# A change to a kernel

A Trainium2 kernel in raw Bass. Each change is traced through the code before it is run; then its result is given, and at the end why.

## The inputs

From the reference program:

~~~python
kernel_name = 'mk_adaln_ffn_d1_seqx_r8_d5fad7'
~~~

The reference program's inputs, by name, type and shape:

~~~text
x: float32 [16, 128, 128]
cond_64: float32 [16, 64]
mask_BxS_bf1: bool [16, 128]
L0_cond_g_norm: float32 [128]
L0_cond_Wq: float32 [128, 1024]
L0_cond_Wkv: float32 [128, 128]
L0_cond_q_scale: float32 [64]
L0_cond_k_scale: float32 [64]
L0_cond_null_attn_bias: float32 [16]
L0_cond_w0: float32 [1, 128]
L0_cond_b0: float32 [128]
L0_cond_g0: float32 [128]
L0_cond_w1: float32 [128, 128]
L0_cond_b1: float32 [128]
L0_cond_g1: float32 [128]
L0_cond_w2: float32 [128, 16]
L0_cond_b2: float32 [16]
L0_cond_Wout: float32 [1024, 128]
L0_cond_g_out: float32 [128]
L0_ffn_sg: float32 [352, 128]
L0_ffn_su: float32 [352, 128]
L0_ffn_sd: float32 [128, 352]
L0_ffn_rg: float32 [7, 352, 128]
L0_ffn_ru: float32 [7, 352, 128]
L0_ffn_rd: float32 [7, 128, 352]
L0_ffn_wr: float32 [7, 128]
L0_ffn_rb: float32 [7]
~~~

## The kernel

This version passes the check below. Parts that the changes do not touch are left out, as marked.

~~~python
from contextlib import ExitStack
import concourse.bass as bass
from concourse import mybir
ALU = mybir.AluOpType
ACT = mybir.ActivationFunctionType
AX_X = mybir.AxisListType.X
F32 = mybir.dt.float32
F32R = mybir.dt.float32r
I32 = mybir.dt.int32
U32 = mybir.dt.uint32
P = 128
# ... lines 12 to 18 stand in the diff
def adaln_ffn_kernel(nc: bass.Bass, x, cond, mask, g_norm, wq, wkv, q_scale, k_scale, null_bias, w0, b0, g0,
                     w1, b1, g1, w2, b2, wout, g_out, shared_gate, shared_up, shared_down, routed_gate, routed_up, routed_down, router_w, router_bias, out):
    NB, S, D = x.shape
    H = null_bias.shape[0]
    DH = cond.shape[1]
    HD = H * DH
    NE, I, _ = routed_gate.shape
# ... lines 26 to 44 stand in the diff
    E = NE + 1
    EARLY, LATE = range(4), range(4, NE + 1)
    TOP = 2
    ROUTED = (TOP * NB * S + NE * (P - 1)) // P
# ... lines 49 to 54 left out
    with ctx:
        def sb(name, shape, dt=F32):
            return ctx.enter_context(nc.sbuf_tensor(name, shape, dt))
        def sem(name):
            return ctx.enter_context(nc.semaphore(name))
        def shared(tile, at, *shape, parts=P):
            n = 1
            for k in shape:
                n *= k
            dims = " ".join(f"d{k}" for k in range(len(shape)))
            return tile[0:parts, at:at + n].rearrange(f"p ({dims}) -> p {dims}", **{f"d{k}": v for k, v in enumerate(shape)})
        bank = [ctx.enter_context(nc.psum_tensor(f"bank{i}", [P, 512], F32)) for i in range(8)]
# ... lines 67 to 72 left out
        xnT = sb("xnT", [P, NB * S])
        wq_sb = sb("wq_sb", [P, HD])
        wkv_sb = sb("wkv_sb", [P, 2 * DH])
        wo_sb = sb("wo_sb", [P, QT, D])
        gcol = sb("gcol", [P, 1])
        kq = sb("kq", [P, 3])
# ... lines 79 to 86 stand in the diff
        biasm = shared(biasm_space, 0, 2, H, KEYS)
        kdup = shared(biasm_space, 0, NB + 1, 2, DH)
        madd = sb("madd", [P, NB, KEYS])
        b2r = sb("b2r", [P, H])
# ... lines 91 to 99 left out
        qT = shared(q_space, 0, 2, QT * P)
# ... lines 101 to 104 left out
        sq = sb("sq", [P, QT * P])
# ... lines 106 to 108 left out
        rn = sb("rn", [P, 2, H])
        norm_in = sb("norm_in", [P, 2, 32])
        p_space = sb("p_space", [P, 2 * H * KEYS])
# ... lines 112 to 125 stand in the diff
        graw = tuple(shared(tile, at, 2, ICH, D, parts=IC) for tile, at in ((oT_space, 0), (oT_space, GRAW), (o_space, 2 * DRAW)))
        draw = tuple(shared(tile, at, DRAW) for tile, at in ((o_space, 0), (o_space, DRAW), (oT_space, 2 * GRAW)))
# ... lines 128 to 134 stand in the diff
        YT = xnT
        yh = sb("yh", [P, 2, P], F32R)
        yl = sb("yl", [P, 2, P], F32R)
        act_sb = shared(sq, 0, 2, I)
# ... lines 139 to 165 left out
        before = shared(q_space, 2 * P, P)
# ... lines 167 to 176 left out
        gor = sb("gor", [P, D])
        dma_x = [sem(f"dma_x{g}") for g in range(NB // 4)]
        dma_wq, dma_scales, dma_mask, dma_mlp0, dma_mlp, dma_rows, dma_null, dma_wo = (sem(n) for n in (
            "dma_wq", "dma_scales", "dma_mask", "dma_mlp0", "dma_mlp", "dma_rows", "dma_null", "dma_wo"))
# ... lines 181 to 197 stand in the diff
        sums_kept, sums_turned = sem("sums_kept"), sem("sums_turned")
        (rows_filled, rows_sent, sort_consts, load_made, ranks_made, table_made, row_index_made, send0_made, send1_made,
         tile_turned, dest_kept) = (sem(n) for n in (
             "rows_filled rows_sent sort_consts load_made ranks_made table_made row_index_made send0_made send1_made "
             "tile_turned dest_kept").split())
        rows_loaded = [sem(f"rows_loaded{m}") for m in range(RING)]
        result_sent = [sem(f"result_sent{m}") for m in range(RING)]
        result_loaded = [sem(f"result_loaded{g}") for g in range(NB // 4)]
        (mlp_normed, mlp_active, mlp_turned, mlp_kept, mlp_made, hrev_made, w_scaled, x_centred, x_squared, x_normed,
         x_turned, xT_kept, kv_made, k_kept, v_kept, kq_made, nullb_made, k_squared, k_normed, k_turned, kT_kept, kT_odd_kept, y_centred, y_squared, y_normed,
         y_turned, yT_kept, router_turned, router_kept, logits_made, gap_made, gap_exped) = (sem(n) for n in (
# ... lines 209 to 212 left out
        def spread(ap, n):
            return ap.unsqueeze(2).to_broadcast([ap.shape[0], ap.shape[1], n])
# ... lines 215 to 229 stand in the diff
                     "shared" if u - k < NB else "routed")
            for u in range(RING):
                single(u)
            with eng.Fori(0, NB // RING - 1) as i:
# ... lines 234 to 307 left out
        def _(pool):
            done = 0
            def own(ins):
                nonlocal done
                done += 1
                ins.then_inc(pool_step, 1)
                pool.wait_ge(pool_step, done)
            own(nc.gpsimd.memset(ident[:, :], 0.0))
            nc.gpsimd.affine_select(out=ident[:, :], in_=ident[:, :], compare_op=ALU.not_equal, fill=1.0, base=0,
                                    pattern=[[-1, P]], channel_multiplier=1).then_inc(const_made, 1)
            own(nc.gpsimd.memset(hsel[:, :, :], 1.0))
            own(nc.gpsimd.affine_select(out=hsel[:, :, :], in_=hsel[:, :, :], compare_op=ALU.is_ge, fill=0.0, base=0,
                                        pattern=[[2 * DH, QT // GROUPS], [-DH, P // GROUPS]], channel_multiplier=1))
            nc.gpsimd.affine_select(out=hsel[:, :, :], in_=hsel[:, :, :], compare_op=ALU.is_ge, fill=0.0, base=DH - 1,
                                    pattern=[[-2 * DH, QT // GROUPS], [DH, P // GROUPS]], channel_multiplier=-1).then_inc(const_made, 1)
            nc.gpsimd.iota(pos[:, :], pattern=[[0, 1]], base=P - 1, channel_multiplier=-1,
# ... lines 324 to 339 stand in the diff
            nc.gpsimd.iota(dest[:, :, :], pattern=[[NB * S, TOP], [S, NB]], base=0, channel_multiplier=1).then_inc(const_made, 1)
            nc.gpsimd.memset(row_index[:, :, :], 0).then_inc(const_made, 1)
            nc.gpsimd.memset(dest_ring[:, :], 0).then_inc(const_made, 1)
            nc.gpsimd.memset(tile_expert[:, :], 1).then_inc(const_made, 1)
            pool.wait_ge(dma_wq, 48)
            nc.gpsimd.tensor_scalar(wkv_sb[:, :], wkv_sb[:, :], gcol[:, 0:1], None, ALU.mult).then_inc(w_scaled, 1)
            nc.gpsimd.tensor_scalar(wq_sb[:, :], wq_sb[:, :], gcol[:, 0:1], None, ALU.mult).then_inc(w_scaled, 1)
            pool.wait_ge(w_scaled, 2)
            pool.wait_ge(dma_mask, 16)
            nc.gpsimd.tensor_scalar(madd[:, :, 0:S], mask_u8[:, :, :], 1.0, -NEG, ALU.subtract, ALU.mult).then_inc(mask_made, 1)
            def split_expert(e):
                for k in range(2):
                    pool.wait_ge(expert_kept, 2 * e + k + 1)
                    nc.gpsimd.tensor_copy(GH[:, e, k, :], whole[e % 2][:, k, :]).then_inc(expert_split, 1)
                    pool.wait_ge(expert_split, 4 * e + 2 * k + 1)
                    nc.gpsimd.tensor_tensor(GL[:, e, k, :], whole[e % 2][:, k, :], GH[:, e, k, :].bitcast(F32), ALU.subtract).then_inc(expert_split, 1)
# ... lines 356 to 391 stand in the diff
            nc.gpsimd.memset(run_up[:, :, :, :], 0.0).then_inc(sort_consts, 1)
            nc.gpsimd.memset(tiles_up[:, :, :], 0.0).then_inc(sort_consts, 1)
            pool.wait_ge(sort_consts, 3)
            nc.gpsimd.affine_select(out=before[:, :], in_=ones[:, :], compare_op=ALU.is_gt, fill=0.0, base=0,
                                    pattern=[[1, P]], channel_multiplier=-1).then_inc(sort_consts, 1)
            pool.wait_ge(sort_consts, 4)
            pool.wait_ge(y_normed, 2)
            nc.gpsimd.tensor_copy(send[0][:, :, 0:D], y_sb[:, :, :]).then_inc(send0_made, 1)
            pool.wait_ge(rows_filled, 16)
            pool.wait_ge(row_index_made, 1)
# ... lines 402 to 407 stand in the diff
            def send_result(r, m):
                pool.wait_ge(down_kept, r + (NB + 1))
                nc.gpsimd.indirect_dma_start(
                    out=result_dram[:, :], out_offset=bass.IndirectOffsetOnAxis(ap=dest_ring[:, m:m + 1], axis=0),
# ... lines 412 to 417 left out
        def keep_expert(act, e):
            for k in range(2):
                act.wait_ge(expert_turned, 3 * e + k + 1)
# ... lines 421 to 430 left out
        def _(act):
# ... lines 432 to 438 left out
            act.dma_start(mask_u8[:, :, :], bass.AP(mask.tensor, 0, [[0, P], [S, NB], [1, S]])).then_inc(dma_mask, 16)
            act.wait_ge(mlp_normed, 1)
            nc.scalar.activation(hA[:, :], hA[:, :], ACT.Silu).then_inc(mlp_active, 1)
            for g in range(NB // 4):
# ... lines 443 to 450 stand in the diff
            act.dma_start(router_sb[:, :], router_w).then_inc(dma_rows, 16)
            act.dma_start(wo_sb[:, :, :], wout.rearrange("(t p) n -> p t n", p=P)).then_inc(dma_wo, 16)
            keep_expert(act, 0)
            for g in range(NB // 4):
                act.wait_ge(x_turned, g + 1)
                nc.scalar.activation(xnT[:, g * 512:(g + 1) * 512], bank[g % 4][:, :], ACT.Copy).then_inc(xT_kept, 1)
# ... lines 457 to 463 stand in the diff
            act.wait_ge(dma_scales, 16 * SCALE_DMAS)
# ... lines 465 to 470 stand in the diff
                for k in range(2):
                    rows = slice(k * DH, (k + 1) * DH)
                    last = nc.scalar.activation(KB[rows, 4 * g:4 * g + 4, k, 0:S],
# ... lines 474 to 476 left out
            def square_y(k):
                b = slice(0, Y_FIRST) if k == 0 else slice(Y_FIRST, NB)
                act.wait_ge(y_centred, k + 1)
                nc.scalar.activation(y_squares[:, b, :], y_sb[:, b, :], ACT.Square).then_inc(y_squared, 1)
            def step(t, p, on):
                q = 1 - p
                def keep_q(c):
                    if on(0):
# ... lines 485 to 510 stand in the diff
                        act.wait_ge(p_turned, n + 1)
                        need(act, mixed, n - 1)
                        nc.scalar.activation(pT[:, c % 2, :], bank[turned_bank(t, c)][:, :], ACT.Copy).then_inc(p_kept, 1)
                def keep_sums():
# ... lines 515 to 543 stand in the diff
                if g == Y_FIRST // 4:
                    square_y(1)
                act.wait_ge(y_turned, g + 1)
                nc.scalar.activation(YT[:, g * 512:(g + 1) * 512], bank[g % 4][:, :], ACT.Copy).then_inc(yT_kept, 1)
            act.wait_ge(y_normed, 2)
            nc.scalar.activation(send[1][:, :, 0:D], y_sb[:, :, :], ACT.Copy).then_inc(send1_made, 1)
            act.wait_ge(gap_made, 1)
            nc.scalar.activation(share[:, 1, :], share[:, 3, :], ACT.Exp).then_inc(gap_exped, 1)
            def step(u, m, lap, kind):
                if kind(3):
                    n = u - 3
                    act.wait_ge(h_turned, n + 1)
                    need(act, down_made, n - 1)
                    nc.scalar.activation(hT[:, (m - 3) % 2, :], bank[4 + (m - 3) % 2][0:IC, 0:ICH * P],
                                         ACT.Copy).then_inc(hT_kept, 1)
                if kind(0):
                    need(act, up_made, u - 1)
                    if kind(0) == "shared":
                        src = YT[:, bass.ds(u * P, P)]
                    else:
                        act.wait_ge(tile_turned, u - (NB - 1))
                        src = bank[6][:, 0:P]
                    nc.scalar.activation(yh[:, m % 2, :], src, ACT.Copy).then_inc(yh_made, 1)
                if kind(1):
                    n = u - 1
                    act.wait_ge(gate_made, n + 1)
                    need(act, h_made, n - 1)
                    nc.scalar.activation(act_sb[:, (m - 1) % 2, :], bank[2 * ((m - 1) % 2)][:, 0:I], ACT.Silu).then_inc(silu_made, 1)
# ... lines 572 to 574 left out
        def _(dve):
            done = 0
            def own(ins):
                nonlocal done
                done += 1
# ... lines 580 to 587 stand in the diff
                    last = nc.vector.scalar_tensor_tensor(y, tmp, 1.5, y, ALU.add, ALU.mult)
# ... lines 589 to 591 left out
            def layer_norm_small(g):
# ... lines 593 to 597 left out
                nc.vector.tensor_tensor(hA[:, :], hA[:, :], mlp_r[:, g, :], ALU.mult).then_inc(mlp_normed, 1)
# ... lines 599 to 625 left out
            for g in range(NB // 4):
                dve.wait_ge(kv_made, g + 1)
                kv = bank[g % 4][:, :].rearrange("p (b n) -> p b n", b=4)
# ... lines 629 to 648 left out
            for g in range(0, NB // 4, 2):
                dve.wait_ge(k_turned, g + 1)
                for k in range(2):
                    rows = slice(k * DH, (k + 1) * DH)
# ... lines 653 to 657 left out
            for k in range(2):
                rows = slice(k * DH, (k + 1) * DH)
# ... lines 660 to 685 left out
            def gain_y(k):
                b = y_part(k)
                nc.vector.tensor_tensor(y_sb[:, b, :], y_sb[:, b, :], gor[:, :].unsqueeze(1).to_broadcast([P, b.stop - b.start, D]),
                                        ALU.mult).then_inc(y_normed, 1)
            def step(t, p, on):
                q = 1 - p
                def scores(c):
                    if on(1):
                        n = NCH * (t - 1) + c
                        dve.wait_ge(scored, n + 1)
                        dve.wait_ge(biasm_made, n + 1)
# ... lines 697 to 704 stand in the diff
                            last = nc.vector.scalar_tensor_tensor(Pb[:, q, h, :], src, rn[:, q, h:h + 1],
# ... lines 706 to 744 stand in the diff
                        def link(ins):
# ... lines 746 to 750 left out
                        sums = bank[7][:, P:2 * P].rearrange("p (j m) -> p j m", j=GROUPS)[:, :, 0:H // GROUPS]
                        link(nc.vector.tensor_scalar(norm_in[:, 0, 0:H].rearrange("p (i j r) -> p i j r", j=GROUPS, r=2),
# ... lines 753 to 776 stand in the diff
            nc.vector.tensor_copy(router_wT[:, 0:NE], bank[4][:, 0:NE]).then_inc(router_kept, 1)
# ... lines 778 to 780 left out
            for k in range(TOP):
                nc.vector.tensor_copy(send[k][:, :, DEST_AT].bitcast(I32), dest[:, k, :]).then_inc((send0_made, send1_made)[k], 1)
# ... lines 783 to 837 left out
            def step(u, m, lap, kind):
                if kind(0):
                    if kind(0) == "routed":
                        r = u - NB
                        dve.wait_ge(rows_loaded[m], 16 * (lap - NB // RING + 1))
                        src = bank[6][:, 0:P]
                    else:
                        src = YT[:, bass.ds(u * P, P)]
                    dve.wait_ge(yh_made, u + 1)
                    nc.vector.tensor_tensor(yl[:, m % 2, :], src, yh[:, m % 2, :].bitcast(F32), ALU.subtract).then_inc(yl_made, 1)
                    if kind(0) == "routed":
                        nc.vector.tensor_copy(share_of[:, bass.ds(r, 1)], rows_in[:, m, SHARE_AT:DEST_AT])
                        nc.vector.tensor_copy(dest_of[:, bass.ds(r, 1)], rows_in[:, m, DEST_AT:ROW].bitcast(U32)).then_inc(dest_kept, 1)
                if kind(1):
                    n, q = u - 1, (m - 1) % 2
                    dve.wait_ge(silu_made, n + 1)
                    dve.wait_ge(up_made, n + 1)
                    need(dve, h_turned, n - 1)
                    up = bank[2 * q + 1][:, 0:I]
                    if kind(1) == "shared":
                        ins = nc.vector.tensor_tensor(h_sb[:, q, 0:I], act_sb[:, q, :], up, ALU.mult)
                    else:
                        dve.wait_ge(dest_kept, n - NB + 1)
                        ins = nc.vector.scalar_tensor_tensor(h_sb[:, q, 0:I], act_sb[:, q, :], share_of[:, bass.ds(n - NB, 1)],
                                                             up, ALU.mult, ALU.mult)
                    ins.then_inc(h_made, 1)
                if kind(3):
                    n, q = u - 3, (m - 3) % RING
                    dve.wait_ge(down_made, n + 1)
                    if kind(3) == "shared":
                        xb = xs[:, bass.ds(n, 1), :].rearrange("p a d -> p (a d)")
                        nc.vector.tensor_tensor(xb, bank[7][:, 0:D], xb, ALU.add).then_inc(down_kept, 1)
                    else:
                        lap_n = lap - (1 if m < 3 else 0)
                        need(dve, result_sent[q], 16 * (lap_n - NB // RING))
                        nc.vector.tensor_copy(result[:, q, :], bank[7][:, 0:D])
                        nc.vector.tensor_copy(dest_ring[:, q:q + 1], dest_of[:, bass.ds(n - NB, 1)]).then_inc(down_kept, 1)
# ... lines 875 to 882 left out
        def _(pe):
            def turn(out, in_):
                n = in_.shape[0]
                return nc.tensor.transpose(out, in_, ident[0:n, 0:n])
            def mm(out, a, b, start, stop):
                return nc.tensor.matmul(out, a, b, start=start, stop=stop, skip_group_check=True)
# ... lines 889 to 932 left out
            pe.wait_ge(mlp_kept, 3)
# ... lines 934 to 939 stand in the diff
                    pe.wait_ge(k_normed, b // 4 + 1)
                if b == NB:
                    pe.wait_ge(kT_kept, 1)
                last = turn(bank[b // 4 % 4][:, (b % 4) * P:(b % 4 + 1) * P], kdup[:, b, :, :].rearrange("p a d -> p (a d)"))
                if b % 4 == 3 or b == NB:
# ... lines 945 to 993 stand in the diff
                        if at == 5:
                            need(pe, p_kept, n)
                        for k in range(HC):
                            last = turn(bank[at][:, k * P:(k + 1) * P], Pb[:, p, c * HC + k, 0:S])
                        last.then_inc(p_turned, 1)
                def mix(c):
# ... lines 1000 to 1029 stand in the diff
                                      sq[:, k * P:(k + 1) * P], i == 0, k >= QT - GROUPS)
                        last.then_inc(sumsq_made, 1)
                def turn_sums():
# ... lines 1033 to 1066 stand in the diff
                mix(0)
                turn_p(1)
# ... lines 1069 to 1071 left out
                turn_p(2)
                sum_squares()
# ... lines 1074 to 1083 stand in the diff
                pe.wait_ge(y_normed, 1 if batches.start == 0 else 2)
                for b in batches:
                    last = turn(bank[b // 4][:, (b % 4) * P:(b % 4 + 1) * P], y_sb[:, b, :])
# ... lines 1087 to 1101 left out
            def step(u, m, lap, kind):
# ... lines 1103 to 1111 left out
                if kind(1):
# ... lines 1113 to 1116 left out
                    for k, made in ((0, gate_made), (1, up_made)):
                        o = bank[2 * q + k][:, 0:I]
                        high, low = (w[:, bass.ds(e, 1), k, :].rearrange("p a i -> p (a i)") for w in (GH, GL))
# ... lines 1120 to 1157 left out
    for i, (shape, dtype) in enumerate(_OUTS):
# ... lines 1159 to 1164 left out
~~~

## The check

Each version is built for the chip and then run in the instruction-level simulator with its race detector on. The run must end, and the outputs must be finite and agree with the reference within bounds. A version can fail by a data race, a semaphore race, a deadlock, NaN or inf, wrong values, a read of memory that it has not written, or a refusal by the build. The simulator fills memory that was never written with NaN and refuses most reads of bytes that still belong to an earlier tile. The race detector takes semaphore waits and drains, with what follows from them, as order. Queue order serves between TensorE's matmuls and transposes, except in the row-tile case below; on another engine it does not order a compute instruction's write after an earlier compute instruction's read, whatever the distance. It also counts as data races, when nothing orders them, two engines on one PSUM bank and 32-partition quadrant, reads included; two matmuls from different row tiles of one tiling mode into one bank and quadrant; and two Pool instructions in which different Q7 cores both read or both write the same 16 partitions, the cores being counted from each operand's start partition. A wait on an engine's compute instruction covers its earlier compute instructions. Most reads of SBUF or PSUM bytes last written under another tensor's name are refused, padding included.

## Change 1, to the kernel above

~~~diff
--- before.py
+++ after.py
@@ -12,7 +12,7 @@
 NEG = -1e30
 EPS = 1e-5
 NORM_GUARD_SQ = 1e-24
-RSQRT_MAGIC = float(0x5F3759DF)
+RSQRT_MAGIC = 0x5F3759DF
 def need(eng, sem, value):
     if not isinstance(value, int) or value > 0:
         eng.wait_ge(sem, value)
@@ -26,19 +26,16 @@
     assert S == P and D == P and 2 * DH == P
     SCALE = 8.0
     KEYS = S + 1
-    VW = DH + 1
     HC = 4
     NCH = H // HC
     QT = HD // P
     HALF = QT // 2
     GROUPS = 4
-    STAGES = 4
-    PEEL = 4
-    Y_FIRST = NB - STAGES
+    STAGES = 3
+    Y_FIRST = NB - 4
     CHAIN = 11
-    CONSTS = 21
+    CONSTS = 20
     MLP0_DMAS, MLP_DMAS, ROW_DMAS, SCALE_DMAS, EXPERT_DMAS = 3, 5, 4, 5, 5
-    NULL_ROWS = 5 * H
     ICH = 3
     IC = P
     PAIR = 2 * P
@@ -79,8 +76,10 @@
         stat = sb("stat", [P, 8, 32])
         kraw = sb("kraw", [P, NB + 1, DH])
         KB = sb("KB", [P, NB, 2, KEYS])
-        V1 = sb("V1", [P, NB, VW])
-        NV = sb("NV", [NULL_ROWS, H, VW], F32R)
+        V = sb("V", [P, NB, DH])
+        vcol = sb("vcol", [P, 1])
+        vsel = sb("vsel", [P, QT, H])
+        null_out = sb("null_out", [H, D])
         bias = sb("bias", [P, H, KEYS])
         biasm_space = sb("biasm_space", [P, 2 * H * KEYS])
         BIASM_FREE = 2 * ICH * IC + 2 * ICH * P
@@ -112,14 +111,13 @@
         Pb = shared(p_space, 0, 2, H, KEYS)
         squares = shared(p_space, 0, NB, D)
         ksq = shared(p_space, H * KEYS, NB + 1, DH)
-        null_v = shared(biasm_space, (NB + 1) * 2 * DH, H, VW, parts=NULL_ROWS)
-        mx = sb("mx", [P, 2, H])
+        low = sb("low", [P, 2, H])
+        den = sb("den", [P, 2, H])
+        inv = sb("inv", [P, 2, H])
+        ints = sb("ints", [P, 2, H], I32)
         pT = sb("pT", [P, 2, HC * P])
-        pnT = sb("pnT", [NULL_ROWS, P], F32R)
-        pn3 = sb("pn3", [P, NULL_ROWS // H, H], F32R)
-        inv_den = sb("inv_den", [P, HC])
+        pnT = sb("pnT", [H, P])
         o_space = sb("o_space", [P, 2 * HD])
-        o_sb = shared(o_space, 0, 2, HD)
         oT_space = sb("oT_space", [P, 2 * QT * P])
         oT = shared(oT_space, 0, 2, QT * P)
         GRAW, DRAW = 2 * ICH * D, ICH * IC
@@ -128,7 +126,7 @@
         y_sb = xn
         y_squares = xnT[:, :].rearrange("p (b d) -> p b d", b=NB)
         send = (shared(p_space, 0, NB, ROW), shared(biasm_space, BIASM_FREE, NB, ROW))
-        whole = (shared(p_space, H * KEYS + (NB + 1) * DH, 2, I), shared(biasm_space, (NB + 1) * 2 * DH + H * VW, 2, I))
+        whole = (shared(p_space, H * KEYS + (NB + 1) * DH, 2, I), shared(biasm_space, (NB + 1) * 2 * DH, 2, I))
         GH = sb("GH", [P, E, 2, I], F32R)
         GL = sb("GL", [P, E, 2, I], F32R)
         DT = sb("DT", [IC, E, ICH, D])
@@ -181,17 +179,15 @@
         dma_expert = [sem(f"dma_expert{i}") for i in range(len(graw))]
         bias_stored, bias_loaded, out_stored = sem("bias_stored"), sem("bias_loaded"), sem("out_stored")
         const_made, pool_step, dve_step = (sem(n) for n in ("const_made", "pool_step", "dve_step"))
-        mask_made, null_made, null_split, pn_high, pn_split = (sem(n) for n in (
-            "mask_made", "null_made", "null_split", "pn_high", "pn_split"))
+        mask_made, null_made, null_turned, null_kept = (sem(n) for n in ("mask_made", "null_made", "null_turned", "null_kept"))
         expert_turned, expert_kept, expert_split, expert_low, expert_down = (sem(n) for n in (
             "expert_turned", "expert_kept", "expert_split", "expert_low", "expert_down"))
         q_made, q_kept, q_squared, sumsq_made, rnorm_step, rnorm_made = (sem(n) for n in (
             "q_made", "q_kept", "q_squared", "sumsq_made", "rnorm_step", "rnorm_made"))
-        biasm_made, scored, biased, maxed, shifted, exped = (sem(n) for n in (
-            "biasm_made", "scored", "biased", "maxed", "shifted", "exped"))
-        p_turned, p_kept, pn_turned, pn_kept, mixed, den_made, o_kept = (sem(n) for n in (
-            "p_turned", "p_kept", "pn_turned", "pn_kept", "mixed", "den_made", "o_kept"))
-        o_turned, oT_kept, y_made, y_kept = (sem(n) for n in ("o_turned", "oT_kept", "y_made", "y_kept"))
+        biasm_made, scored, biased, maxed, exped, inv_made, p_normed = (sem(n) for n in (
+            "biasm_made", "scored", "biased", "maxed", "exped", "inv_made", "p_normed"))
+        p_turned, p_kept, pn_turned, pn_kept, mixed, oT_kept, y_made, y_kept = (sem(n) for n in (
+            "p_turned", "p_kept", "pn_turned", "pn_kept", "mixed", "oT_kept", "y_made", "y_kept"))
         yh_made, yl_made, gate_made, up_made, silu_made, h_made, h_turned, hT_kept, down_made, down_kept, fin_made = (
             sem(n) for n in ("yh_made", "yl_made", "gate_made", "up_made", "silu_made", "h_made", "h_turned",
                              "hT_kept", "down_made", "down_kept", "fin_made"))
@@ -215,15 +211,10 @@
         def row(v, n=P):
             return bass.AP(v.tensor, v.offset, [[0, n], [1, v.shape[-1]]])
         def run_steps(eng, step):
-            for t in range(PEEL):
-                step(t, t % 2, lambda k, t=t: 0 <= t - k < NB)
-            with eng.Fori(0, (NB - PEEL) // 2) as i:
-                for p in range(2):
-                    step(2 * i + (PEEL + p), p, lambda k: True)
-            for t in range(NB, NB + STAGES):
+            for t in range(NB + STAGES):
                 step(t, t % 2, lambda k, t=t: 0 <= t - k < NB)
         def turned_bank(t, c):
-            return (5, 0, 1, 2)[c] if isinstance(t, int) and t == NB + 1 else 5
+            return (5, 0, 1, 2)[c] if t == NB + 1 else 5
         def run_tiles(eng, step):
             def single(u):
                 step(u, u % RING, u // RING, lambda k: None if not 0 <= u - k < TILES else
@@ -324,16 +315,15 @@
                            allow_small_or_imprecise_dtypes=True).then_inc(const_made, 1)
             nc.gpsimd.iota(iota7[:, :], pattern=[[1, NE]], base=0, channel_multiplier=0,
                            allow_small_or_imprecise_dtypes=True).then_inc(const_made, 1)
-            nc.gpsimd.memset(V1[:, :, DH:VW], 1.0).then_inc(const_made, 1)
+            nc.gpsimd.memset(vsel[:, :, :], 0.0).then_inc(const_made, 1)
             for d in draw:
                 nc.gpsimd.memset(d[:, I:ICH * IC], 0.0).then_inc(const_made, 1)
             nc.gpsimd.memset(KB[:, :, :, :], 0.0).then_inc(const_made, 1)
             nc.gpsimd.memset(hrevT[:, P:2 * P], NEG).then_inc(const_made, 1)
             nc.gpsimd.memset(fill_row[:, 0:DEST_AT], 0.0).then_inc(const_made, 1)
             nc.gpsimd.memset(madd[:, :, S:KEYS], 0.0).then_inc(const_made, 1)
-            nc.gpsimd.memset(null_v[:, :, DH:VW], 1.0).then_inc(const_made, 1)
-            nc.gpsimd.memset(NV[:, :, :].bitcast(F32), 0.0).then_inc(const_made, 1)
-            nc.gpsimd.memset(pn3[:, :, :].bitcast(F32), 0.0).then_inc(const_made, 1)
+            nc.gpsimd.memset(ints[:, 0, :], 1).then_inc(const_made, 1)
+            nc.gpsimd.memset(ints[:, 1, :], RSQRT_MAGIC).then_inc(const_made, 1)
             nc.gpsimd.memset(fill_row[:, DEST_AT:ROW].bitcast(I32), NOWHERE).then_inc(const_made, 1)
             nc.gpsimd.iota(iota_tile[:, :], pattern=[[1, ROUTED]], base=0, channel_multiplier=0,
                            allow_small_or_imprecise_dtypes=True).then_inc(const_made, 1)
@@ -356,36 +346,48 @@
                     pool.wait_ge(expert_split, 4 * e + 2 * k + 2)
             pool.wait_ge(mask_made, 1)
             split_expert(0)
-            pool.wait_ge(dma_null, 16)
+            pool.wait_ge(dma_null, 32)
             pool.wait_ge(const_made, CONSTS)
-            for at in (0, 2 * H, 4 * H):
-                rows = slice(at, at + H)
-                nc.gpsimd.affine_select(out=null_v[rows, :, :], in_=null_v[rows, :, :], compare_op=ALU.is_equal, fill=0.0,
-                                        base=0, pattern=[[-1, H], [0, VW]], channel_multiplier=1).then_inc(null_made, 1)
-            pool.wait_ge(null_made, 3)
+            for r in range(2):
+                rows = slice(r * DH, (r + 1) * DH)
+                nc.gpsimd.tensor_copy(vsel[rows, :, :].rearrange("p t h -> p (t h)")[:, r::H + 2],
+                                      vcol[rows, :].to_broadcast([DH, QT])).then_inc(null_made, 1)
+            pool.wait_ge(null_made, 2)
             for e in EARLY[1:]:
                 split_expert(e)
-            for at in (0, 2 * H, 4 * H):
-                rows = slice(at, at + H)
-                nc.gpsimd.tensor_copy(NV[rows, :, :], null_v[rows, :, :]).then_inc(null_split, 1)
-            rows = slice(2 * H, 3 * H)
-            pool.wait_ge(null_split, 3)
-            nc.gpsimd.tensor_tensor(NV[rows, :, :], null_v[rows, :, :], NV[rows, :, :].bitcast(F32), ALU.subtract).then_inc(null_split, 1)
             pool.wait_ge(nullb_made, 1)
-            pool.wait_ge(null_split, 4)
             pool.wait_ge(bias_loaded, 16)
             def step(t, p, on):
-                for c in range(NCH):
-                    heads = slice(c * HC, (c + 1) * HC)
-                    if on(1):
-                        pool.wait_ge(maxed, NCH * (t - 1) + c + 1)
-                        v = Pb[:, 1 - p, heads, :]
-                        nc.gpsimd.tensor_tensor(v, v, spread(mx[:, 1 - p, heads], KEYS),
-                                                ALU.subtract).then_inc(shifted, 1)
+                def add_mask(c):
                     if on(0):
+                        heads = slice(c * HC, (c + 1) * HC)
+                        if c == 0:
+                            need(pool, biased, NCH * (t - 1))
                         nc.gpsimd.tensor_tensor(biasm[:, p, heads, :], bias[:, heads, :],
-                                                madd[:, bass.ds(t, 1), :].to_broadcast([P, HC, KEYS]),
-                                                ALU.add).then_inc(biasm_made, 1)
+                                                madd[:, t:t + 1, :].to_broadcast([P, HC, KEYS]), ALU.add).then_inc(biasm_made, 1)
+                def square_q(c):
+                    if on(0):
+                        half = slice(c * HALF * P, (c + 1) * HALF * P)
+                        pool.wait_ge(q_kept, 2 * t + c + 1)
+                        need(pool, sumsq_made, t)
+                        nc.gpsimd.tensor_tensor(sq[:, half], qT[:, p, half], qT[:, p, half], ALU.mult).then_inc(q_squared, 1)
+                def norm_p(c, back):
+                    if on(back):
+                        b = t - back
+                        pool.wait_ge(inv_made, NCH * b + c + 1)
+                        heads = slice(c * HC, (c + 1) * HC)
+                        v = Pb[:, b % 2, heads, :]
+                        nc.gpsimd.tensor_tensor(v, v, spread(inv[:, b % 2, heads], KEYS), ALU.mult).then_inc(p_normed, 1)
+                add_mask(0)
+                square_q(0)
+                norm_p(NCH - 1, 2)
+                add_mask(1)
+                square_q(1)
+                norm_p(0, 1)
+                add_mask(2)
+                norm_p(1, 1)
+                add_mask(3)
+                norm_p(2, 1)
             run_steps(pool, step)
             pool.wait_ge(y_kept, NB)
             nc.gpsimd.memset(ones[:, :], 1.0).then_inc(sort_consts, 1)
@@ -402,6 +404,7 @@
             for k, made in ((0, send0_made), (1, send1_made)):
                 pool.wait_ge(made, 3)
                 for b in range(NB):
+                    need(pool, down_kept, min((k * NB + b) // 2, NB - 3))
                     nc.gpsimd.indirect_dma_start(
                         out=sent_dram[:, :], out_offset=bass.IndirectOffsetOnAxis(ap=row_index[:, k, b:b + 1], axis=0),
                         in_=send[k][:, b, :], in_offset=None).then_inc(rows_sent, 16)
@@ -443,8 +446,8 @@
                 b = slice(4 * g, 4 * g + 4)
                 act.wait_ge(x_centred, g + 1)
                 nc.scalar.activation(squares[:, b, :], xn[:, b, :], ACT.Square).then_inc(x_squared, 1)
-            act.dma_start(null_v[:, :, 0:DH], bass.AP(cond.tensor, cond[1, :].offset,
-                                                      [[0, NULL_ROWS], [0, H], [1, DH]])).then_inc(dma_null, 16)
+            for at in (0, DH):
+                act.dma_start(vcol[at:at + DH, :], cond[1, :].rearrange("(p a) -> p a", a=1)).then_inc(dma_null, 16)
             act.dma_start(nullb[:, :], row(null_bias)).then_inc(dma_rows, 16)
             act.dma_start(gor[:, :], row(g_out)).then_inc(dma_rows, 16)
             act.dma_start(rbr[:, :], row(router_bias)).then_inc(dma_rows, 16)
@@ -457,7 +460,7 @@
             for g in range(NB // 4):
                 act.wait_ge(k_kept, g + 1)
                 kv = bank[g % 4][:, :].rearrange("p (b n) -> p b n", b=4)
-                nc.scalar.activation(V1[:, 4 * g:4 * g + 4, 0:DH], kv[:, :, DH:2 * DH], ACT.Copy).then_inc(v_kept, 1)
+                nc.scalar.activation(V[:, 4 * g:4 * g + 4, :], kv[:, :, DH:2 * DH], ACT.Copy).then_inc(v_kept, 1)
             act.wait_ge(mlp_normed, 2)
             nc.scalar.activation(hA[:, :], hA[:, :], ACT.Silu).then_inc(mlp_active, 1)
             act.wait_ge(k_kept, NB // 4)
@@ -465,6 +468,8 @@
             nc.scalar.activation(ksq[:, :, :], kraw[:, :, :], ACT.Square).then_inc(k_squared, 1)
             for e in EARLY[1:]:
                 keep_expert(act, e)
+            act.wait_ge(null_turned, 1)
+            nc.scalar.activation(null_out[:, :], bank[7][0:H, 0:D], ACT.Copy).then_inc(null_kept, 1)
             act.wait_ge(kq_made, 1)
             for g in range(1, NB // 4, 2):
                 act.wait_ge(k_turned, g + 1)
@@ -485,26 +490,27 @@
                         half = slice(c * HALF * P, (c + 1) * HALF * P)
                         act.wait_ge(q_made, 2 * t + c + 1)
                         need(act, scored, NCH * (t - 1))
+                        if t >= 2:
+                            act.wait_ge(q_squared, 2 * (t - 1))
                         nc.scalar.activation(qT[:, p, half].rearrange("p (k s) -> p k s", k=HALF),
                                              bank[4][:, :].rearrange("p (k s) -> p k s", k=HALF)[:, :, ::-1], ACT.Copy).then_inc(q_kept, 1)
-                        act.wait_ge(q_kept, 2 * t + c + 1)
-                        need(act, sumsq_made, t)
-                        if isinstance(t, int) and t == 0:
-                            act.wait_ge(mask_made, 1)
-                        nc.scalar.activation(sq[:, half], qT[:, p, half], ACT.Square).then_inc(q_squared, 1)
-                def exp(c, back=1):
+                def exp(c, back):
                     if on(back):
-                        act.wait_ge(shifted, NCH * (t - back) + c + 1)
-                        v = Pb[:, q if back == 1 else p, c * HC:(c + 1) * HC, :]
-                        nc.scalar.activation(v, v, ACT.Exp).then_inc(exped, 1)
+                        b = t - back
+                        act.wait_ge(maxed, NCH * b + c + 1)
+                        for h in range(c * HC, (c + 1) * HC):
+                            v = Pb[:, b % 2, h, :]
+                            last = nc.scalar.activation(v, v, ACT.Exp, bias=low[:, b % 2, h:h + 1],
+                                                        accum_out=den[:, b % 2, h:h + 1])
+                        last.then_inc(exped, 1)
                 def prepare(k):
-                    if isinstance(t, int) and t < 2:
+                    if t < 2:
                         keep_expert(act, LATE[2 * t + k])
                 def keep_pn():
                     if on(2):
                         act.wait_ge(pn_turned, t - 1)
-                        need(act, mixed, NCH * (t - 2))
-                        nc.scalar.activation(pnT[:, :], bank[7][0:NULL_ROWS, 0:P], ACT.Copy).then_inc(pn_kept, 1)
+                        need(act, y_made, t - 2)
+                        nc.scalar.activation(pnT[:, :], bank[4][0:H, 0:P][:, ::-1], ACT.Copy).then_inc(pn_kept, 1)
                 def keep_pT(c):
                     if on(2):
                         n = NCH * (t - 2) + c
@@ -515,29 +521,29 @@
                     if on(0):
                         act.wait_ge(sumsq_made, t + 1)
                         nc.scalar.activation(sums_sb[:, :], bank[7][:, 0:P], ACT.Copy).then_inc(sums_kept, 1)
-                def keep_oT(c):
-                    if on(3):
-                        act.wait_ge(o_turned, 2 * (t - 3) + c + 1)
+                def keep_oT(g):
+                    if on(2):
+                        act.wait_ge(mixed, NCH * (t - 2) + 2 * (g + 1))
                         need(act, y_made, t - 3)
-                        nc.scalar.activation(oT[:, q, c * HALF * P:(c + 1) * HALF * P].rearrange("p (k s) -> p k s", k=HALF),
-                                             bank[4][:, :].rearrange("p (k s) -> p k s", k=HALF)[:, :, ::-1], ACT.Copy).then_inc(oT_kept, 1)
-                exp(3, back=2)
+                        nc.scalar.activation(oT[:, p, g * HALF * P:(g + 1) * HALF * P].rearrange("p (k s) -> p k s", k=HALF),
+                                             bank[6][:, :].rearrange("p (k s) -> p k s", k=HALF)[:, :, ::-1], ACT.Copy).then_inc(oT_kept, 1)
+                exp(3, 2)
+                if t == NB + 1:
+                    square_y(0)
                 keep_q(0)
                 keep_pT(0)
-                keep_pn()
                 prepare(0)
                 keep_q(1)
                 prepare(1)
-                exp(0)
+                exp(0, 1)
                 keep_pT(1)
-                if isinstance(t, int) and t == NB + 1:
-                    square_y(0)
-                exp(1)
+                keep_oT(0)
+                exp(1, 1)
                 keep_pT(2)
                 keep_sums()
                 keep_pT(3)
-                keep_oT(0)
-                exp(2)
+                exp(2, 1)
+                keep_pn()
                 keep_oT(1)
             run_steps(act, step)
             for g in range(NB // 4):
@@ -580,8 +586,10 @@
                 ins.then_inc(dve_step, 1)
                 dve.wait_ge(dve_step, done)
             def rsqrt(y, v, tmp, own):
-                own(nc.vector.tensor_scalar(tmp.bitcast(I32), v.bitcast(I32), 1, None, ALU.logical_shift_right))
-                own(nc.vector.tensor_scalar(y.bitcast(I32), tmp.bitcast(I32), -1.0, RSQRT_MAGIC, ALU.mult, ALU.add))
+                n = v.shape[1]
+                own(nc.vector.tensor_tensor(tmp.bitcast(I32), v.bitcast(I32), ints[:, 0, 0:1].to_broadcast([P, n]),
+                                            ALU.logical_shift_right))
+                own(nc.vector.tensor_tensor(y.bitcast(I32), ints[:, 1, 0:1].to_broadcast([P, n]), tmp.bitcast(I32), ALU.subtract))
                 for k in range(3):
                     own(nc.vector.tensor_tensor(tmp, y, y, ALU.mult))
                     own(nc.vector.scalar_tensor_tensor(tmp, tmp, -0.5, v, ALU.mult, ALU.mult))
@@ -697,8 +705,7 @@
                         if c == 0:
                             dve.wait_ge(rnorm_made, t)
                             need(dve, p_turned, NCH * (t - 2))
-                            need(dve, pn_split, t - 2)
-                            need(dve, shifted, NCH * (t - 2))
+                            need(dve, pn_turned, t - 2)
                         for k in range(HC):
                             h = c * HC + k
                             src = bank[2 * (c % 2) + k // 2][:, (k % 2) * KEYS:(k % 2 + 1) * KEYS]
@@ -706,39 +713,21 @@
                                                                   biasm[:, q, h, :], ALU.mult, ALU.add)
                         last.then_inc(biased, 1)
                         dve.wait_ge(biased, n + 1)
-                        nc.vector.tensor_reduce(mx[:, q, c * HC:(c + 1) * HC], Pb[:, q, c * HC:(c + 1) * HC, :],
-                                                AX_X, ALU.max).then_inc(maxed, 1)
+                        nc.vector.tensor_reduce(low[:, q, c * HC:(c + 1) * HC], Pb[:, q, c * HC:(c + 1) * HC, :],
+                                                AX_X, ALU.max, negate=True).then_inc(maxed, 1)
+                def invert(c, back):
+                    if on(back):
+                        b = t - back
+                        dve.wait_ge(exped, NCH * b + c + 1)
+                        heads = slice(c * HC, (c + 1) * HC)
+                        nc.vector.reciprocal(inv[:, b % 2, heads], den[:, b % 2, heads]).then_inc(inv_made, 1)
                 def prepare(k):
-                    if isinstance(t, int) and t < 2:
+                    if t < 2:
                         low_expert(LATE[2 * t + k])
-                def split_pn():
-                    if on(2):
-                        dve.wait_ge(exped, NCH * (t - 1))
-                        need(dve, pn_turned, t - 2)
-                        nc.vector.tensor_copy(pn3[:, 0, :], Pb[:, p, :, S]).then_inc(pn_high, 1)
-                        dve.wait_ge(pn_high, t - 1)
-                        nc.vector.tensor_copy(pn3[:, 2, :], pn3[:, 0, :].bitcast(F32))
-                        nc.vector.tensor_tensor(pn3[:, 4, :], Pb[:, p, :, S], pn3[:, 0, :].bitcast(F32),
-                                                ALU.subtract).then_inc(pn_split, 1)
-                def keep_o(c):
-                    if on(2):
-                        n = NCH * (t - 2) + c
-                        dve.wait_ge(mixed, n + 1)
-                        av = bank[6][:, 0:HC * VW].rearrange("p (h d) -> p h d", h=HC)
-                        need(dve, o_kept, n)
-                        nc.vector.reciprocal(inv_den[:, :], av[:, :, DH]).then_inc(den_made, 1)
-                        dve.wait_ge(den_made, n + 1)
-                        if isinstance(t, int) and t == 2:
-                            dve.wait_ge(expert_turned, 3 * E)
-                        if c == 0:
-                            need(dve, o_turned, 2 * (t - 3))
-                        nc.vector.tensor_tensor(o_sb[:, p, c * HC * DH:(c + 1) * HC * DH].rearrange("p (h d) -> p h d", h=HC),
-                                                av[:, :, 0:DH], spread(inv_den[:, :], DH), ALU.mult).then_inc(o_kept, 1)
                 def keep_y():
-                    if on(4):
-                        dve.wait_ge(y_made, t - 3)
-                        nc.vector.tensor_copy(y_sb[:, bass.ds(t - 4, 1), :].rearrange("p a d -> p (a d)"),
-                                              bank[7][:, 0:D]).then_inc(y_kept, 1)
+                    if on(3):
+                        dve.wait_ge(y_made, t - 2)
+                        nc.vector.tensor_copy(y_sb[:, t - 3, :], bank[7][:, 0:D]).then_inc(y_kept, 1)
                 def norms():
                     if on(0):
                         links = 0
@@ -753,24 +742,23 @@
                                                      sums.rearrange("p j (i r) -> p i j r", r=2), NORM_GUARD_SQ, None, ALU.max))
                         rsqrt(rn[:, p, :], norm_in[:, 0, 0:H], norm_in[:, 1, 0:H], link).then_inc(rnorm_made, 1)
                         assert links == CHAIN
-                split_pn()
-                if isinstance(t, int) and t == NB + 1:
+                if t == NB + 1:
                     centre_y(0)
                 scores(0)
+                invert(3, 2)
                 scores(1)
                 prepare(0)
                 prepare(1)
-                keep_o(0)
                 keep_y()
-                keep_o(1)
+                invert(0, 1)
                 scores(2)
-                keep_o(2)
+                invert(1, 1)
                 scores(3)
+                invert(2, 1)
                 norms()
-                keep_o(3)
-                if isinstance(t, int) and t == NB + 1:
+                if t == NB + 1:
                     scale_y(0)
-                if isinstance(t, int) and t == NB + 2:
+                if t == NB + 2:
                     gain_y(0)
             run_steps(dve, step)
             dve.wait_ge(router_turned, 1)
@@ -934,6 +922,12 @@
             turn(bank[7][0:H, 0:P], hrev[:, :]).then_inc(mlp_turned, 1)
             for n in EARLY[1:]:
                 expert(n)
+            pe.wait_ge(hrev_made, 1)
+            pe.wait_ge(null_made, 2)
+            pe.wait_ge(dma_wo, 16)
+            for k in range(QT):
+                last = mm(bank[7][0:H, 0:D], vsel[:, k, :], wo_sb[:, k, :], k == 0, k == QT - 1)
+            last.then_inc(null_turned, 1)
             pe.wait_ge(v_kept, NB // 4)
             for b in range(NB + 1):
                 if b < NB and b % 4 == 0:
@@ -945,49 +939,45 @@
                     last.then_inc(k_turned, 1)
             def step(t, p, on):
                 q = 1 - p
-                if isinstance(t, int) and t > NB:
-                    pe.wait_ge(y_kept, t - 4)
                 def scores(c):
                     if on(1):
                         n = NCH * (t - 1) + c
                         pe.wait_ge(q_kept, 2 * t)
-                        if isinstance(t, int) and t == 1 and c == 0:
+                        if n == 0:
                             pe.wait_ge(kT_kept, NB // 8 + 1)
                             pe.wait_ge(kT_odd_kept, NB // 8)
                         need(pe, biased, n - 1)
                         for k in range(2):
                             tile = 2 * c + k
                             last = mm(bank[2 * (c % 2) + k][:, 0:2 * KEYS], qT[:, q, tile * P:(tile + 1) * P],
-                                      KB[:, bass.ds(t - 1, 1), :, :].rearrange("p a k n -> p (a k n)"), True, True)
+                                      KB[:, t - 1, :, :].rearrange("p k n -> p (k n)"), True, True)
                         last.then_inc(scored, 1)
                 def queries(c):
                     if on(0):
-                        if isinstance(t, int) and t == 0 and c == 0:
+                        if t == 0 and c == 0:
                             pe.wait_ge(expert_down, len(EARLY))
+                        need(pe, q_kept, 2 * t + c)
                         if c == 0:
-                            need(pe, oT_kept, 2 * (t - 3))
-                        else:
-                            pe.wait_ge(q_kept, 2 * t + 1)
+                            need(pe, pn_kept, t - 2)
                         for k in range(HALF):
                             tile = c * HALF + k
                             last = mm(bank[4][:, k * P:(k + 1) * P], wq_sb[:, tile * P:(tile + 1) * P],
-                                      xnT[:, bass.ds(t * P, P)], True, True)
+                                      xnT[:, t * P:(t + 1) * P], True, True)
                         last.then_inc(q_made, 1)
                 def prepare(k):
-                    if isinstance(t, int) and t < 2:
+                    if t < 2:
                         expert(LATE[2 * t + k])
                 def turn_pn():
                     if on(2):
-                        pe.wait_ge(pn_split, t - 1)
-                        need(pe, rnorm_made, min(t, NB) if isinstance(t, int) else t)
-                        turn(bank[7][0:NULL_ROWS, 0:P], pn3[:, :, :].rearrange("p a h -> p (a h)").bitcast(F32)).then_inc(pn_turned, 1)
+                        pe.wait_ge(p_normed, NCH * (t - 1))
+                        pe.wait_ge(q_kept, 2 * min(t + 1, NB))
+                        need(pe, pn_kept, t - 2)
+                        turn(bank[4][0:H, 0:P], Pb[:, p, :, S]).then_inc(pn_turned, 1)
                 def turn_p(c):
                     if on(2):
                         n = NCH * (t - 2) + c
-                        pe.wait_ge(exped, n + 1)
-                        if isinstance(n, int) and n == 0:
-                            pe.wait_ge(null_split, 4)
-                            pe.wait_ge(dma_wo, 16)
+                        pe.wait_ge(p_normed, n + 1)
+                        if n == 0:
                             pe.wait_ge(expert_low, 2 * len(LATE))
                             pe.wait_ge(expert_down, E)
                         at = turned_bank(t, c)
@@ -1000,30 +990,29 @@
                     if on(2):
                         n = NCH * (t - 2) + c
                         pe.wait_ge(p_kept, n + 1)
-                        pe.wait_ge(pn_kept, t - 1)
-                        need(pe, o_kept, n)
-                        mm(bank[6][:, 0:HC * VW], pnT[:, :],
-                           NV[:, c * HC:(c + 1) * HC, :].rearrange("p h d -> p (h d)"), True, False)
-                        for k in range(HC):
-                            last = mm(bank[6][:, k * VW:(k + 1) * VW], pT[:, c % 2, k * P:(k + 1) * P],
-                                      V1[:, bass.ds(t - 2, 1), :].rearrange("p a d -> p (a d)"), False, k == HC - 1)
+                        if c % 2 == 0:
+                            need(pe, oT_kept, 2 * (t - 2) + c // 2)
+                        for r in range(2):
+                            last = mm(bank[6][r * DH:(r + 1) * DH, (c % 2) * 2 * P:(c % 2 + 1) * 2 * P], V[:, t - 2, :],
+                                      pT[:, c % 2, :].rearrange("p (k r s) -> p r k s", k=2, r=2)[:, r, :, :], True, True)
                         last.then_inc(mixed, 1)
                 def project():
-                    if on(4):
-                        if not isinstance(t, int) or t - 2 < NB:
-                            pe.wait_ge(pn_kept, t - 1)
-                        pe.wait_ge(oT_kept, 2 * (t - 3))
+                    if on(3):
+                        pe.wait_ge(oT_kept, 2 * (t - 2))
+                        pe.wait_ge(pn_kept, t - 2)
+                        pe.wait_ge(null_kept, 1)
+                        need(pe, rnorm_made, min(t, NB))
+                        need(pe, y_kept, t - 3)
                         for k in range(QT):
-                            last = mm(bank[7][:, 0:D], oT[:, p, k * P:(k + 1) * P], wo_sb[:, k, :], k == 0, k == QT - 1)
-                        last.then_inc(y_made, 1)
+                            mm(bank[7][:, 0:D], oT[:, q, k * P:(k + 1) * P], wo_sb[:, k, :], k == 0, False)
+                        mm(bank[7][:, 0:D], pnT[:, :], null_out[:, :], False, True).then_inc(y_made, 1)
                 def sum_squares():
                     if on(0):
                         pe.wait_ge(q_squared, 2 * t + 2)
-                        if isinstance(t, int) and t == 0:
-                            pe.wait_ge(hrev_made, 1)
-                        need(pe, y_kept, t - 3)
-                        if not isinstance(t, int) or t >= 2:
-                            pe.wait_ge(pn_kept, t - 1)
+                        need(pe, y_kept, t - 2)
+                        pe.wait_ge(hrev_made, 1)
+                        pe.wait_ge(null_kept, 1)
+                        need(pe, rnorm_made, t)
                         for k in range(QT):
                             i, j = divmod(k, GROUPS)
                             last = mm(bank[7][j * (P // GROUPS):(j + 1) * (P // GROUPS), 0:P], hsel[:, i, :],
@@ -1033,34 +1022,20 @@
                     if on(0):
                         pe.wait_ge(sums_kept, t + 1)
                         turn(bank[7][:, P:2 * P], sums_sb[:, :]).then_inc(sums_turned, 1)
-                def turn_o(c):
-                    if on(3):
-                        if c == 0:
-                            pe.wait_ge(o_kept, NCH * (t - 2))
-                            pe.wait_ge(q_kept, 2 * t + 2 if not isinstance(t, int) or t < NB else 2 * NB)
-                        need(pe, oT_kept, 2 * (t - 3) + c)
-                        for k in range(HALF):
-                            tile = c * HALF + k
-                            last = turn(bank[4][:, k * P:(k + 1) * P], o_sb[:, q, tile * P:(tile + 1) * P])
-                        last.then_inc(o_turned, 1)
-                if isinstance(t, int) and t == NB + 1:
-                    for c in range(NCH - 1):
+                if t == NB + 1:
+                    for c in range(NCH):
                         turn_p(c)
                     turn_pn()
-                    turn_p(NCH - 1)
                     mix(0)
                     mix(1)
                     project()
-                    turn_o(0)
                     mix(2)
                     mix(3)
-                    turn_o(1)
                     return
                 scores(0)
                 queries(0)
                 turn_p(0)
                 scores(1)
-                turn_pn()
                 prepare(0)
                 queries(1)
                 prepare(1)
@@ -1074,10 +1049,9 @@
                 scores(3)
                 mix(2)
                 turn_p(3)
-                turn_o(0)
                 turn_sums()
+                turn_pn()
                 mix(3)
-                turn_o(1)
             run_steps(pe, step)
             turn(bank[4][:, 0:NE], router_sb[:, :]).then_inc(router_turned, 1)
             for batches in (range(Y_FIRST), range(Y_FIRST, NB)):
~~~

### Trace

1. Hunks in order.
- Constants: `RSQRT_MAGIC` becomes an int, STAGES 3, `Y_FIRST = NB - 4`, CONSTS 20.
- Buffers: V1, NV, null_v, mx, pn3, inv_den and o_sb go. V, vcol, vsel, null_out, low, den, inv and ints come. pnT becomes [H, P], and `whole[1]` moves down to (NB+1)*2*DH.
- Semaphores: null_turned, null_kept, inv_made and p_normed come. shifted, pn_split, o_kept, o_turned and others go.
- `run_steps`: fully unrolled over NB+3 steps.
- Pool: constants, the vsel build, add_mask, square_q, norm_p, and paced row sends.
- ACT: vcol DMAs, V, null_out, Exp with bias and accumulator, keep_pn from bank 4, keep_oT from bank 6.
- DVE: rsqrt through ints, negated max, reciprocal, keep_y one step earlier.
- PE: null product in bank 7, turn_pn in bank 4, mix straight into transposed form in bank 6, project with a K=H tail.
The visible shapes (HC=4, NCH=4, HALF*P=512) give H=16, QT=8. NB=16 is used for the numbers.

2. CONSTS. Old increments: ident, hsel, pos, iota7, V1, three draw memsets, KB, hrevT, fill_row, madd, null_v, NV, pn3, fill_row tail, iota_tile, dest, row_index, dest_ring, tile_expert, which is 21. Three leave, vsel replaces V1, and two ints memsets enter: 20. It matches.

3. vsel. The flat index is t*16+h, and the wanted h is 2t+r, giving 18t+r. `[:, r::H + 2]` takes r, r+18, ..., r+126, eight entries, equal to QT. Both vcol halves arrive under `dma_null, 32`. The memset is ordered by `const_made, CONSTS`, and PE waits `null_made, 2`. null_out[h] is then the sum over d of v[d]*wo[64h+d], which suits `pnT`. Values agree.

4. Bank 7 for the null product. hrev's transpose sits there, and `pe.wait_ge(hrev_made, 1)` stands before the overwrite. ACT's read is covered by `null_kept` in sum_squares and project. Could hrev_made depend on the later k transposes? Its producer is left out; the printed wait chain on Pool (`split_expert(0)`, then null_made) and on ACT (EARLY experts, then null_turned) shows no cycle.

5. mix. For c and r, the output is bank[6][64r:64r+64, 256(c%2):+256], from V [P,64] and pT heads 2k+r. Head 4c+2k+r lands in tile 2c+k, rows 64r+d, which is wo_sb's row order. Both matmuls use all 128 rows, so only column tiles differ. Each has start=True and nothing accumulates, so cleared bits do no harm. 256 fp32 columns fit a bank. `need(pe, oT_kept, 2 * (t - 2) + c // 2)` at c=0 and c=2 keeps PE off bank 6 while ACT reads it; ACT waits mixed 4(t-2)+2(g+1).

6. Softmax. low holds the negated maximum, so Exp(x+low) is right, and den sums 129 keys including the null column. Exp of batch b waits maxed 4b+c+1. Reuse of low and Pb at step t writes batch t-1 over t-3. `p_turned, NCH * (t - 2)` covers batches through t-3, through p_normed, inv_made and exped in turn; `pn_turned, t - 2` covers column S. inv follows the same wait. den of b is rewritten after maxed of b, which follows DVE's invert of b-2.

7. biasm and q. add_mask(0) waits biased 4(t-1), i.e. batches 0..t-2. qT: keep_q waits `q_squared` 2(t-1), so Pool's squares through step t-2 are finished, and scored 4(t-1). sq waits sumsq_made t. The removed mask_made wait on ACT was for sq's first write; Pool now writes sq and has `pool.wait_ge(mask_made, 1)`.

8. Bank 4. turn_pn waits q_kept 2*min(t+1,NB), so ACT has read both query halves. queries(0) in step t+1 needs pn_kept t-1, i.e. batch t-2 kept. pnT is overwritten after y_made t-2, which covers project of t-3.

9. Bank 7 in a middle step, t=8. project waits rnorm_made 8 and y_kept 5. sum_squares waits y_kept 6, i.e. project's result of this step has been copied. keep_sums precedes turn_sums through sums_kept. All reads by ACT and DVE are closed before each PE write. The K=16 tail shares the group with K=128 matmuls, so is it another row tile? It starts at row 0 and a 16-row tile is not the 128-row mode, so it is not two row tiles of one mode; the first matmul alone has start.

10. Deadlock, t=8. ACT's exp(3,2) uses step-7 maxima. DVE runs scores(0), then invert(3,2). Pool passes add_mask(0), square_q(0) after queries(0), then norm_p(3,2), then square_q(1), which frees sum_squares. keep_y waits project, which precedes sum_squares in the remaining order (the three lines there are left out, but scores(2), mix(1) and project are what is missing). That project needs only earlier-step values. invert(0,1) follows, then scores(2), exp(2,1), norms. No cycle appears.

11. Tail, t=17. turn_p(1) writes bank 0, last read by DVE's scores(2) of batch 15. p_normed 62 comes from inv_made 62, and invert(1,1) follows scores(2) on DVE, so the read is closed. Banks 1 and 2 close likewise through invert(2,1) and invert(3,2), after scores(3). At t=18 project waits pn_kept 16, which also frees bank 4 for the router transpose. Dropping `y_kept, t - 4` is covered by project's y_kept t-3.

12. oT shares space with graw. Its first write is now at t=2, after mixed, behind turn_p's `expert_down, E`; closed. whole[1] ends at 2176+2I, inside biasm_space; split_expert waits its own completions before biasm writes.

13. Row sends wait down_kept up to NB-3=13. Shared tile u=15 retires n=12, so 13 is reached before u=16 blocks on rows_loaded. No hang.

14. rsqrt. ints is Pool-written, const increments 13 and 14; DVE reads it from the first layer norm. Does DVE wait const_made there? Those lines (589 to 625) are left out, and the old rsqrt needed no constant. No printed line shows the order or its lack. Arithmetic: the Trainium skill's VectorE page says integers are converted to fp32, so the magic rounds as the old float did, and three Newton steps absorb it. The chain stays 1+2+8=11.

15. Weighing: every printed access closes. The riskiest new access is DVE's read of ints, whose ordering wait would be in unprinted lines. Among printed ones the riskiest is bank 0 at t=NB+1, closed by invert(1,1) standing after scores(2). The forecast is a pass, with that reservation.

Verdict before the run: it passes the check (chance of passing: 64 in 100).

### Result

The version passed the check. It also gave the right result on a Trainium2 chip.

## Why change 1 passed

A near version failed with a data race:

~~~text
PsumBankConflict: PSUM bank conflict (core 0): PE WRITE(bank7) and the earlier DVE READ(bank7) both use PSUM bank 7, partitions 0-31, and nothing orders them: the earlier instruction is DVE instruction #701 and engine PE is only synchronized with DVE instructions through #700.
Prior Instruction I-3349 : DVE TensorCopy wait:S[y_made]>=15 out=[dt.float32@xn_set+1792:[[2048, 128], [1, 128]]] in=[dt.float32@bank7_set:[[512, 128], [1, 128]]]  update:S[y_kept]++1
[cut]
~~~

From that version to this one:

~~~diff
--- before.py
+++ after.py
@@ -1003,4 +1003,5 @@
                         pe.wait_ge(null_kept, 1)
                         need(pe, rnorm_made, min(t, NB))
+                        need(pe, y_kept, t - 3)
                         for k in range(QT):
                             mm(bank[7][:, 0:D], oT[:, q, k * P:(k + 1) * P], wo_sb[:, k, :], k == 0, False)
~~~

The break could most easily come in the tail, at bank 7. `project` starts a new group there while DVE's `keep_y` may still be reading the previous result. The line that prevents it is `need(pe, y_kept, t - 3)` in `project`.

Up to t=16 that wait adds nothing: `sum_squares` of the step before already waited `need(pe, y_kept, t - 2)`. `sum_squares` last runs at t=15. At t=17 `turn_p` still covers the read, since p_normed 62 and above follow inverts that DVE issues after `keep_y` of t=16. At t=18 only `project` runs on PE. Its other waits (`oT_kept`, `pn_kept`, `null_kept`, `rnorm_made`) reach no further on DVE than `invert(3, 2)` of t=17, which stands just before `keep_y`.

The near version lacks that one line. Its message names the DVE copy waiting `y_made` >= 15 and writing at offset 1792 = 14*128, which is batch 14, copied at t=17. PE knew DVE through #700, likely that reciprocal; the copy is #701. The PE write is not identified, but is likely `project` at t=18, where the missing wait asks `y_kept` 15. The rule, from the message and the check: PE may not write a bank and quadrant while DVE's read is unordered. The Trainium skill's PSUM page makes such an overlap a hardware error.

The trace in hindsight. The forecast was right. Steps 9 and 11 decided it: step 9 gives `y_kept` 5 at t=8, and step 11 says the dropped wait "is covered by project's y_kept t-3". Both counts hold.

The trace did not see that this line is redundant through t=17 and alone carries t=18, and it ranked ints and bank 0 as riskier.

Step 14 left DVE's first read of `ints` open because those lines are left out; the pass settles for the simulator that it is ordered and its values serve. Step 10 guessed the three missing PE lines, and step 4 an unseen producer of `hrev_made`; the run shows no deadlock. Step 9's view of the 16-row tail beside 128-row matmuls was a guess, and no race was reported.

To carry over. When a software pipeline is unrolled and its stages stop one by one, recheck each PSUM bank's reader-to-writer wait in the last steps, where a wait that another stage supplied in the middle steps is no longer issued.
